# A change to a kernel

A Trainium2 kernel in raw Bass. Each change is traced through the code before it is run; then its result is given, and at the end why.

## The inputs

From the reference program:

~~~python
kernel_name = 'mk_gnn_resnorm_d2_gnn_r64_2c0baa'
~~~

The reference program's inputs, by name, type and shape:

~~~text
x: float32 [50000, 128]
src: int32 [12500]
dst: int32 [12500]
edge_attr_128: float32 [12500, 128]
L0_gnn_W_self0: float32 [128, 128]
L0_gnn_W_neigh0: float32 [128, 128]
L0_gnn_b0: float32 [128]
L0_gnn_W_self1: float32 [128, 128]
L0_gnn_W_neigh1: float32 [128, 128]
L0_gnn_b1: float32 [128]
L1_gnn_Wq: float32 [128, 512]
L1_gnn_bq: float32 [512]
L1_gnn_Wk: float32 [128, 512]
L1_gnn_bk: float32 [512]
L1_gnn_Wv: float32 [128, 512]
L1_gnn_bv: float32 [512]
L1_gnn_We: float32 [128, 512]
L1_gnn_be: float32 [512]
L1_gnn_Wskip: float32 [128, 512]
L1_gnn_bskip: float32 [512]
L1_gnn_ln_g: float32 [512]
L1_gnn_ln_b: float32 [512]
L1_gnn_Wlin: float32 [512, 128]
L1_gnn_blin: float32 [128]
~~~

## The kernel

This version passes the check below. Parts that the changes do not touch are left out, as marked.

~~~python
from contextlib import ExitStack
import concourse.bass as bass
from concourse import mybir
P = 128
F32 = mybir.dt.float32
BF16 = mybir.dt.bfloat16
I32 = mybir.dt.int32
U16 = mybir.dt.uint16
NOWHERE = 65535
ALU = mybir.AluOpType
ACT = mybir.ActivationFunctionType
AX = mybir.AxisListType
# ... lines 13 to 17 left out
def gnn_kernel(nc, x, src, dst, edge_attr, Ws0, Wn0, b0, Ws1, Wn1, b1, Wq, bq, Wk, bk, Wv, bv, We, be,
               Wskip, bskip, ln_g, ln_b, Wlin, blin, out):
    N, D = x.shape
    E = src.shape[0]
    HC = Wq.shape[1]
    H = HC // D
    SCALE = float(D) ** -0.5
    R = 4
    BLK = R * P
    NBLK = -(-N // BLK)
    NT = -(-E // P)
    TAIL = E - (NT - 1) * P
    TILES = 104
    assert TILES >= NT + 3 and TILES >= NBLK + 3 and D == P and H == 4
# ... lines 32 to 34 left out
    GT, LAG, XT, XD = 7, 10, 12, 20
# ... lines 36 to 41 left out
    with ExitStack() as ctx:
        def sb(name, shape, dt=F32):
            return ctx.enter_context(nc.sbuf_tensor(name, shape, dt))
        def bank(name):
            return ctx.enter_context(nc.psum_tensor(name, [P, 512], F32))
        def sem(name):
            return ctx.enter_context(nc.semaphore(name))
        ident = sb("ident", [P, P])
        dst_row = sb("dst_row", [P, TILES * P], U16)
        Ws0_s, Wn0_s, Ws1_s, Wn1_s = (sb(n, [P, D]) for n in ("Ws0_s", "Wn0_s", "Ws1_s", "Wn1_s"))
        Wv_s, We_s, Wskip_s = (sb(n, [P, HC]) for n in ("Wv_s", "We_s", "Wskip_s"))
# ... lines 53 to 64 left out
        neg1 = sb("neg1", [P, 1])
# ... lines 66 to 76 left out
        fol = sb("fol", [P, P + 1])
# ... lines 78 to 86 left out
        def carve(n):
            a = carve_at[0]
            carve_at[0] += n
            assert carve_at[0] <= 2 * ROWS * P
# ... lines 91 to 132 left out
        d_ea = [carve(D) for _ in range(4)]
        d_x1s = [carve(D) for _ in range(4)]
        d_x1d = [carve(D) for _ in range(XD)]
        d_xT = [carve(3 * D) for _ in range(XT)]
        d_same = [carve(P) for _ in range(2)]
        d_al, d_at = carve(H * NT), carve(H * NT)
        d_sel = carve(H * TILES)
        d_vex = carve(HC)
        d_on = [carve(HC) for _ in range(4)]
        d_onT = carve(HC)
        d_junk = carve(BLK)
        d_x1c = [carve(D) for _ in range(4)]
        d_z = [carve(D) for _ in range(2)]
        d_e, d_t = carve(D), carve(D)
        d_w = [carve(D) for _ in range(2)]
        d_out = [carve(D) for _ in range(4)]
        scr = [carve(4) for _ in range(8)]
        d_st, d_st2 = carve(6), carve(6)
        d_mv2 = [carve(2) for _ in range(2)]
        d_nm, d_nm2 = ([carve(1) for _ in range(2)] for _ in range(2))
        d_lw, d_lw2, d_rs2 = (carve(1) for _ in range(3))
        g_fol, g_msk = (carve(-(-NT // GT) * (P + 1)) for _ in range(2))
        g_f, g_m, g_d, g_ex, g_den, g_r, g_at = (carve(P) for _ in range(7))
# ... lines 156 to 164 left out
        def head_tail(t, at):
            return t.rearrange("p (h c) -> p h c", h=H)[:, :, at]
# ... lines 167 to 172 left out
        d_ve = [t[:] for t in c_ve]
# ... lines 174 to 184 left out
        steps, phase_scope = {}, [None]
        def step(name):
            if name not in steps:
                steps[name] = phase_scope[0].enter_context(nc.semaphore(name))
            return steps[name]
# ... lines 190 to 220 left out
        def dma_ve(k):
            return step(f"dma_ve{k}")
# ... lines 223 to 262 left out
        def setup_pool(g):
# ... lines 264 to 267 left out
            g.memset(ident[:], 0.0).then_inc(s_sg, 1)
            g.wait_ge(s_sg, 2)
            g.affine_select(out=ident[:], in_=ident[:], compare_op=ALU.not_equal, fill=1.0, base=0,
# ... lines 271 to 281 left out
            g.memset(neg1[:], -1.0)
# ... lines 283 to 285 left out
        pm = {n: i + 1 for i, n in enumerate(
            ["vcol", "ends", "idx", "s", "sum", "q", "k", "e", "GM", "cl", "skip", "v", "tot", "A", "Be", "rows"])}
        vm = {n: i + 1 for i, n in enumerate(
            ["init", "cast", "rep1", "sc", "C", "vcol", "idx0", "ends", "mean", "cen", "bke", "share", "s", "q", "k",
             "ws1c", "idx1", "split", "deg", "GM", "cl", "rows"])}
        am = {n: i + 1 for i, n in enumerate(["wg", "s", "q", "k", "e", "skip", "v", "A", "Be"])}
        def setup_act(act):
# ... lines 293 to 312 left out
            ld(Wv_s[:], Wv)
# ... lines 314 to 317 left out
            def heads_plus(o, b, at):
                for h in range(H):
                    t = act.activation(o[:, h, :], pb[b][:, h * P:(h + 1) * P], ACT.Identity,
                                       bias=col_s[:, at + h:at + h + 1])
# ... lines 322 to 324 left out
            for h in range(H):
                t = act.activation(Wg_s[:, h, :], set_wlin[:, h, :], ACT.Copy, scale=vcol[:, 22 + h:23 + h])
# ... lines 327 to 334 left out
            act.activation(set_eT.rearrange("p h d -> p (h d)"), pb[3][:], ACT.Copy).then_inc(s_sa, 1)
            p("skip")
            act.activation(Wskip_s[:], pb[6][:], ACT.Copy).then_inc(s_sa, 1)
            p("v")
            act.activation(Wv_s[:], pb[4][:], ACT.Copy).then_inc(s_sa, 1)
            p("A")
            act.activation(Aqk_s[:], pb[1][:], ACT.Copy).then_inc(s_sa, 1)
            p("Be")
            act.activation(Aqe_s[:], pb[2][:], ACT.Copy).then_inc(s_sa, 1)
        def setup_pe(pe):
# ... lines 345 to 348 left out
            def four_heads(b, m):
                for h in range(H):
                    t = pe.transpose(pb[b][:, h * P:(h + 1) * P], m[:, h * P:(h + 1) * P], ident[:])
# ... lines 352 to 359 left out
            pe.transpose(pb[0][:, 0:P], vrow, ident[:]).then_inc(s_sp, 1)
            w("rep1")
            pe.transpose(pb[7][:, 0:P], rows_f[:, 0, P - 1:P].to_broadcast([P, P]), ident[:]).then_inc(s_sp, 1)
            for c in range(3):
                t = pe.transpose(pb[5][:, c * P:(c + 1) * P], rows_f[:, c, :], ident[:])
# ... lines 365 to 385 left out
            pe.matmul(pb[4][:], C_s[:], Wv_s[:]).then_inc(s_sp, 1)
            w("split")
            for c, at in ((0, 1), (1, 0)):
                pe.matmul(pb[5][:, 3 * P + c:3 * P + c + 1], split_T[:, at:at + P], fwd[:, P - 1:P], start=True, stop=False)
                t = pe.matmul(pb[5][:, 3 * P + c:3 * P + c + 1], split_H[:, at:at + P], bwd[:, 0:1], start=False, stop=True)
# ... lines 391 to 400 left out
            pe.transpose(pb[5][:, 0:P], rows_f[:, 3, :], ident[:])
            pe.transpose(pb[5][:, P:2 * P], rows_f[:, 4, :], ident[:]).then_inc(s_sp, 1)
        def setup_dve(v):
            count = [0]
            def d(name, ins):
                ins.then_inc(s_sv, 1)
                count[0] += 1
                assert vm[name] == count[0], name
# ... lines 409 to 415 left out
            v.memset(fol[:, P:P + 1], 0.0)
# ... lines 417 to 435 left out
            v.tensor_reduce(col_s[:, 0:1], Wskip_s[:], AX.X, ALU.add)
# ... lines 437 to 441 left out
            d("C", v.tensor_scalar(C_s[:], ident[:], 1.0 / D, None, ALU.subtract))
# ... lines 443 to 452 left out
            d("mean", v.tensor_reduce(col_s[:, 1:2], pb[6][:, 0:H], AX.X, ALU.add))
# ... lines 454 to 462 left out
            def bias_less_mean(n, b, at, bias):
                p(n)
                v.tensor_reduce(col_s[:, at:at + 4], pb[b][:].rearrange("p (h d) -> p h d", h=H), AX.X, ALU.add)
                v.drain()
                d(n, v.scalar_tensor_tensor(out=col_s[:, at + 4:at + 8], in0=col_s[:, at:at + 4], scalar=-1.0 / D,
                                            in1=vshare[:, bias:bias + 4], op0=ALU.mult, op1=ALU.add))
# ... lines 469 to 472 left out
            v.tensor_reduce(col_s[:, 0:1], Ws1_s[:], AX.X, ALU.add)
# ... lines 474 to 481 left out
            v.tensor_copy(fol[:, 0:P], follows[:, 0:P])
# ... lines 483 to 584 left out
        def b_pe(pe):
            credit(pe, "b_pxT b_pmg b_ph b_px1T b_py")
            with pe.Fori(0, TILES // 4) as i:
                for u in range(4):
# ... lines 589 to 591 left out
                    for r in range(R):
                        t = pe.transpose(PT[:, r * P:(r + 1) * P], b_x[u][:, r * D:(r + 1) * D], ident[:])
# ... lines 594 to 603 left out
                    for r in range(R):
                        t = pe.transpose(PT[:, r * P:(r + 1) * P], b_x1[(u - 2) % 4][:, r * D:(r + 1) * D], ident[:])
# ... lines 606 to 618 left out
        def rows_out(act, u, r):
            return act.activation(b_o[u % 2][:, r * D:(r + 1) * D], b_w[u % 2][:, r * D:(r + 1) * D],
                                  ACT.Identity, scale=brs3[:, r:r + 1], bias=b_nm3[:, r:r + 1])
        def b_act(act):
            credit(act, "b_xT b_x1T b_h1 b_x1 b_o b_e b_ln b_rs")
            with act.Fori(0, TILES // 4) as i:
                for u in range(4):
# ... lines 626 to 628 left out
                    act.activation(b_xT[u % 2], PT[:], ACT.Identity, bias=vcol[:, 1:2]).then_inc(step("b_xT"), 1)
                    act.wait_ge(step("b_z"), made(B_LAG, "b_z", it, 4))
                    act.wait_ge(step("b_t"), freed(B_LAG, "b_t", it, 4, 1))
                    act.activation(b_e, b_z[u % 2], ACT.Exp, bias=neg1[:, 0:1]).then_inc(step("b_e"), 1)
# ... lines 633 to 638 left out
                    act.activation(b_x1T, PT[:], ACT.Copy).then_inc(step("b_x1T"), 1)
                    act.wait_ge(step("b_ph"), made(B_LAG, "b_ph", it, 0))
                    act.wait_ge(step("b_py"), freed(B_LAG, "b_py", it, 0, 1))
                    act.activation(b_h1T, PH[:], ACT.Relu, bias=b0x[:, 0:1]).then_inc(step("b_h1"), 1)
# ... lines 643 to 647 left out
                    act.activation(b_ln, mv(b_mv)[:, :, 1], ACT.Ln, bias=eps[:, 0:1]).then_inc(step("b_ln"), 1)
# ... lines 649 to 651 left out
                    act.activation(b_rs, b_ln, ACT.Exp, scale=-0.5).then_inc(step("b_rs"), 1)
# ... lines 653 to 655 left out
                    for r in range(R):
                        t = act.activation(b_x1[(u - 1) % 4][:, r * D:(r + 1) * D], PY[(u - 1) % 2][:, r * D:(r + 1) * D],
                                           ACT.Copy, bias=1.0, scale=brs1[:, r:r + 1])
                    t.then_inc(step("b_x1"), 1)
        def b_dve(v):
            credit(v, "b_z b_bn1 b_bn2 b_nm3 b_var b_vs b_s1 b_s2 b_t b_w")
            with v.Fori(0, TILES // 4) as i:
                for u in range(4):
# ... lines 664 to 673 left out
                    for r in range(R):
                        t = v.bn_stats(b_st[:, 6 * r:6 * r + 6], b_w[(u - 5) % 2][:, r * D:(r + 1) * D])
# ... lines 676 to 679 left out
                    for r in range(R):
                        t = v.bn_stats(b_st[:, 24 + 6 * r:30 + 6 * r], PY[(u - 1) % 2][:, r * D:(r + 1) * D])
                    t.then_inc(step("b_s1"), 1)
                    wait_apart(v, step("b_s2"), turn_end(it))
                    for r in range(R):
                        t = v.bn_aggr(b_mv[:, 16 + 2 * r:18 + 2 * r], b_st[:, 6 * r:6 * r + 6])
                    t.then_inc(step("b_bn2"), 1)
                    wait_apart(v, step("b_s1"), turn_end(it))
                    for r in range(R):
                        t = v.bn_aggr(b_mv[:, 2 * r:2 * r + 2], b_st[:, 24 + 6 * r:30 + 6 * r])
# ... lines 690 to 708 left out
        def b_pool(g):
# ... lines 710 to 738 left out
            for it in range(TILES):
                if it % 4 == 0 and it < TILES // 2:
                    at = it // 4 * part
                    g.dma_start(dst_row[:, at:at + part], dst[at:at + part].rearrange("(a n) -> a n", a=1)
# ... lines 743 to 748 left out
                for t in range(2 * it, 2 * it + 2):
                    if t < NT:
                        redirect_rows(idx[:, REP, t:t + 1], idx[:, EID, t:t + 1], t % 4)
                    elif t == NT:
                        redirect_rows(split_i[:], tail_i[:, 1:2], t % 4)
                    elif t >= TILES and t - TILES < NT:
# ... lines 755 to 774 left out
        assert NT % R == 2 and NG * BLK <= SLOTS
        def after(eng, name, j):
            if not isinstance(j, int) or j >= 0:
                eng.wait_ge(step(name), j + 1)
        def after_apart(eng, name, j):
            if not isinstance(j, int) or j >= 0:
                wait_apart(eng, step(name), j + 1)
# ... lines 782 to 802 left out
        def split_means(pe, ph, o):
            after(pe, ph + "_col", LAST)
            pe.transpose(pb[1][:, 0:P], a_colT[:], ident[:])
            pe.transpose(pb[1][:, P:2 * P], a_colH[:], ident[:]).then_inc(step(ph + "_pcol"), 1)
# ... lines 807 to 809 left out
        def split_act(act, ph, o, mT):
            act.wait_ge(step(ph + "_pcol"), 1)
            act.activation(a_colR[:], pb[1][:, 0:2 * P], ACT.Copy).then_inc(step(ph + "_colR"), 1)
            act.wait_ge(step(ph + "_pspl"), 1)
            act.activation(tile_of(mT, NT % R), o, ACT.Copy).then_inc(step(ph + "_spl"), 1)
# ... lines 815 to 844 left out
        def a_act(act):
            for s in range(NG + 1):
                if s >= 1:
                    after(act, "a_ph1d", s - 1)
                    after(act, "a_prow", s - 2)
                    act.activation(a_h1dT[:], pb[6][:], ACT.Relu, bias=vcol[:, 0:1]).then_inc(step("a_h1d"), 1)
                if s < NG:
                    after(act, "a_pxs", s)
                    after(act, "a_ph1s", s - 1)
                    act.activation(a_xsT[:], pb[2][:], ACT.Copy).then_inc(step("a_xsT"), 1)
# ... lines 855 to 858 left out
                    act.activation(a_mnT[:, 0:n], pb[4][:, 0:n], ACT.Copy).then_inc(step("a_mnT"), 1)
                    after(act, "a_pxd", s)
                    act.activation(a_xdT[:], pb[3][:], ACT.Copy).then_inc(step("a_xdT"), 1)
                    if s == LAST:
                        split_act(act, "a", tile_of(pb[4], NT % R), a_mnT[:])
        def a_pe(pe):
            for k in range(4):
                pe.wait_ge(dma_y[k], 16 * len(range(k, NT + 1, 4)))
            for s in range(NG + 1):
                if s < NG:
                    pe.wait_ge(dma_a[s % 4], 16 * sum(min(R, NT - R * q) for q in range(s % 4, s + 1, 4)))
                    after(pe, "a_xsT", s - 1)
                    for r in range(R):
                        t = pe.transpose(tile_of(pb[2], r), a_xs[s % 4][:, r, :], ident[:])
# ... lines 873 to 882 left out
                if s < NG:
                    after(pe, "a_xdT", s - 1)
                    for r in range(R):
                        t = pe.transpose(tile_of(pb[3], r), ypart[:, R * s + r, :], ident[:])
                    t.then_inc(step("a_pxd"), 1)
                if s >= 1:
                    after(pe, "a_rows", s - 2)
                    for r in range(R):
                        t = pe.transpose(tile_of(pb[0], r), tile_of(a_h1dT, r), ident[:])
# ... lines 892 to 938 left out
        def c_pe(pe):
# ... lines 940 to 944 left out
            for s in range(NG + 1):
# ... lines 946 to 954 left out
                if s < NG:
                    pe.wait_ge(dma_ce(s % 2), 16 * loads_of(s))
                    after(pe, "c_eT", s - 1)
                    for r in tiles_of(s):
                        t = pe.transpose(tile_of(TE, r), c_ea[s % 2][:, r, :], ident[:])
# ... lines 960 to 971 left out
        def c_act(act):
            def from_even(s, r):
                if s >= 0 and r in tiles_of(s):
                    attr_out(act, lambda o, i: act.activation(o, i, ACT.Copy), s, r)
            for s in range(NG + 2):
                if s < NG:
# ... lines 978 to 981 left out
                    act.activation(c_mnT[s % 2][:, 0:n], MT[s % 2][:, 0:n], ACT.Copy).then_inc(step("c_mnT"), 1)
# ... lines 983 to 986 left out
                if s < NG:
                    after(act, "c_pea", s)
                    after(act, "c_pve1", (R * (s - 1)) // 2 - 1)
                    act.activation(c_eT[s % 2][:].rearrange("p r d -> p (r d)")[:, 0:n], TE[:, 0:n],
                                   ACT.Copy).then_inc(step("c_eT"), 1)
                if s >= 2:
                    j = s - 2
                    after(act, "c_bn", j)
                    act.activation(a_st[:, 32:36], mv(a_st[:, 24:32])[:, :, 1], ACT.Ln, bias=eps[:, 0:1]).then_inc(step("c_l"), 1)
                    after(act, "c_l", j)
                    after(act, "c_n0", j - 1)
                    act.activation(a_st[:, 36:40], a_st[:, 32:36], ACT.Exp, scale=-0.5).then_inc(step("c_r"), 1)
                    after(act, "c_nm", j)
                    landed_before(act, dma_cr(j % 2), j // 2)
                    for r in range(R):
                        t = act.activation(a_rows[j % 2][:, r, :], ypart[:, R * j + r, :], ACT.Identity,
                                           scale=a_st[:, 36 + r:37 + r], bias=a_st[:, 40 + r:41 + r])
# ... lines 1004 to 1006 left out
        def c_dve(v):
# ... lines 1008 to 1011 left out
            for s in range(NG + 2):
# ... lines 1013 to 1026 left out
                if 1 <= s <= NG:
# ... lines 1028 to 1031 left out
                    for r in range(R):
                        t = v.bn_stats(c_stat[j % 2][:, 6 * r:6 * r + 6], ypart[:, R * j + r, :])
                    t.then_inc(step("c_st"), 1)
                    after_apart(v, "c_st", j)
                    after_apart(v, "c_l", j - 1)
                    for r in range(R):
                        t = v.bn_aggr(a_st[:, 24 + 2 * r:26 + 2 * r], c_stat[j % 2][:, 6 * r:6 * r + 6])
# ... lines 1039 to 1043 left out
        def c_sync(sp):
            def load(s):
# ... lines 1046 to 1049 left out
                else:
                    for r in tiles_of(s):
                        at = s * BLK + r * P
                        n = min(P, E - at)
                        sp.dma_start(c_ea[s % 2][0:n, r, :], edge_attr[at:at + n, :]).then_inc(dma_ce(s % 2), 16)
# ... lines 1055 to 1072 left out
                    after(sp, "c_x1", j)
                    sp.dma_start(x1_tab[N + j * BLK:N + (j + 1) * BLK, :].rearrange("(r p) d -> p r d", p=P),
                                 a_rows[j % 2][:]).then_inc(dma_cr(j % 2), 16)
                attr_rows(s - 1, 2)
                attr_rows(s - 1, 3)
            for k in range(2):
                sp.wait_ge(dma_cr(k), 16 * len(range(k, NG, 2)))
            for k in range(VR):
                sp.wait_ge(dma_vs(k), 16 * len(range(k, NT, VR)))
        TB, OTB, PB, GB, VB, OB0, OB1, LB = pb
        OB = (OB0, OB1)
        LY = LB[:, 0:D]
        MEAN, VAR, RS = 0, 1, 2
        def hs(t, h):
# ... lines 1087 to 1092 stand in the diff
            return live(j) and (j % GT == GT - 1 or j == NT - 1)
        def rows_in(g):
            return H * min(GT, NT - GT * g)
        def saves(k, c, step_, skip):
            return len([j for j in range(k, c + 1, step_) if j != skip]) if c >= k else 0
        def saved(eng, queues, n, c):
            if c >= 0:
                k = c % n
                eng.wait_ge(queues[k], 16 * (saves(k, c, n, NT - 1) + saves(k, c, n, 0)))
        def d_sync(sp):
            def load(j):
                after(sp, "d_pT", j - 4)
                n = min(P, E - j * P)
                sp.dma_start(d_ea[j % 4][0:n, :], edge_attr[j * P:j * P + n, :]).then_inc(dma_ea[j % 4], 16)
            def load_values(j):
                after(sp, "d_vs", j - 4)
                sp.dma_start(d_ve[j % 4], ve_tab[j * P:(j + 1) * P, :]).then_inc(dma_ve(j % 4), 16)
            def save(c):
                after(sp, "d_on", c)
                if c < NT - 1:
                    sp.dma_start(f_T[c:c + 1, :], d_on[c % 4][P - 1:P, :]).then_inc(dma_co[c % 4], 16)
                    sp.dma_start(f_s[c:c + 1, 0:4], scr[c % 8][P - 1:P, :]).then_inc(dma_cs[c % 8], 16)
                if c > 0:
                    sp.dma_start(f_H[c - 1:c, :], d_on[c % 4][0:1, :]).then_inc(dma_co[c % 4], 16)
                    sp.dma_start(f_s[c - 1:c, 4:8], scr[c % 8][0:1, :]).then_inc(dma_cs[c % 8], 16)
# ... lines 1118 to 1120 left out
            for it in range(D_TURNS):
                c = it - LAG - 1
                if live(it + 3):
                    load(it + 3)
                if live(it - LAG + 3):
                    load_values(it - LAG + 3)
                if c == 0:
                    sp.wait_ge(step("f_init"), 1)
                if live(c):
                    save(c)
                if ends_group(it - 4):
                    g = (it - 4) // GT
                    n = rows_in(g)
                    after(sp, "g_cut", g)
                    sp.dma_start(cut_m[H * GT * g:H * GT * g + n, :], g_cut[g % 2][0:n, :]).then_inc(dma_gc[g % 2], 16)
                if it == NT + 4:
                    for k in range(2):
                        sp.wait_ge(dma_gc[k], 16 * len(range(k, GROUPS, 2)))
# ... lines 1139 to 1142 left out
        def d_pool(g):
            def gather(j):
                after(g, "d_pT", j - 4)
                after(g, "d_al", j - XD)
                after(g, "d_x1c", j - XD)
                after(g, "d_w", j - XD)
                for a, o, q in ((0, d_x1s[j % 4], dma_xs[j % 4]), (1, d_x1d[j % XD], dma_xd[j % 4])):
# ... lines 1150 to 1154 left out
            for it in range(D_TURNS):
                if live(it + 2):
                    gather(it + 2)
                if live(it - LAG):
                    j = it - LAG
                    g.wait_ge(dma_xd[j % 4], 16 * (j // 4 + 1))
                    after(g, "d_z", j - 4)
                    g.tensor_tensor(d_x1c[j % 4], d_x1d[j % XD], cl[:], ALU.add).then_inc(step("d_x1c"), 1)
                if live(it - LAG - 3):
                    j = it - LAG - 3
                    after(g, "d_o2", j)
                    g.indirect_dma_start(out=out, out_offset=bass.IndirectOffsetOnAxis(ap=idx[:, REP, j:j + 1], axis=0),
                                         in_=d_out[j % 4], in_offset=None, bounds_check=N - 1,
                                         oob_is_err=False).then_inc(dma_o[j % 4], 16)
                if it == NT:
                    g.wait_ge(dma_fx, 16)
                    g.tensor_tensor(f_x1c, f_x1, cl[:], ALU.add).then_inc(step("f_x1c"), 1)
            g.wait_ge(step("f_out"), 1)
            g.indirect_dma_start(out=out, out_offset=bass.IndirectOffsetOnAxis(ap=split_i[:], axis=0),
                                 in_=f_out, in_offset=None, bounds_check=N - 1, oob_is_err=False).then_inc(dma_fo, 16)
            for u in range(4):
                g.wait_ge(dma_o[u], 16 * len(range(u, NT, 4)))
            g.wait_ge(dma_fo, 16)
        FOL = ((VB, 0), (VB, 1), (VB, 2), (OB0, 0), (OB0, 1), (OB0, 2), (OB1, 0), (OB1, 1), (OB1, 2), (OTB, 0), (OTB, 1),
               (OTB, 2), (LB, 0), (LB, 1))
# ... lines 1180 to 1208 stand in the diff
                    after(pe, "g_row", g)
                    pe.transpose(GB[:, 2 * P:2 * P + n], g_at[0:n, :], ident[0:n, 0:n]).then_inc(step("g_pat"), 1)
                if live(b):
                    after(pe, "d_on", b - 2)
                    pe.matmul(OB[b % 2][:], X(b, 1), Wskip_s[:], start=True, stop=False)
                if ends_group(a - 1):
                    g = (a - 1) // GT
                    n = rows_in(g)
                    after(pe, "d_al", a - 1)
                    after(pe, "g_at", g - 1)
                    pe.transpose(GB[0:n, 0:P], d_al[:, H * GT * g:H * GT * g + n], ident[:]).then_inc(step("g_pal"), 1)
                if live(a):
# ... lines 1221 to 1238 stand in the diff
                    for h in range(H):
                        t = pe.matmul(LY, hs(d_onT, h), Wg_s[:, h, :], start=(h == 0), stop=(h == H - 1))
                    t.then_inc(step("d_pY"), 1)
                if it == NT + 6:
                    pe.wait_ge(step("f_mc"), 1)
                    after(pe, "g_at", GROUPS - 1)
                    for h in range(H):
                        t = pe.transpose(hs(GB, h), f_mc[:, h:h + 1].to_broadcast([P, P]), ident[:])
                    t.then_inc(step("f_pa"), 1)
                if it == NT + 8:
                    pe.wait_ge(step("f_w"), 1)
                    pe.matmul(GB[:, 0:H], f_same, f_w[:, 0:H], start=True, stop=False)
                    pe.matmul(GB[:, 0:H], f_same, f_w[:, H:2 * H], start=False, stop=True).then_inc(step("f_pL"), 1)
            pe.wait_ge(step("f_vT"), 1)
            pe.matmul(VB[:], f_same, f_vT, start=True, stop=False)
            pe.wait_ge(step("f_vH"), 1)
            pe.matmul(VB[:], f_same, f_vH, start=False, stop=True).then_inc(step("f_pN"), 1)
            pe.wait_ge(step("f_on"), 1)
            for h in range(H):
                t = pe.transpose(hs(OTB, h), hs(f_on, h), ident[:])
            t.then_inc(step("f_pO"), 1)
            pe.wait_ge(step("f_onT"), 1)
            after(pe, "d_z", NT - 1)
            for h in range(H):
# ... lines 1263 to 1268 stand in the diff
                    after(act, "d_pT", a)
                    after(act, "d_pN", a - XT)
                    act.activation(d_xT[a % XT], TB[:, 0:3 * P], ACT.Copy).then_inc(step("d_xT"), 1)
                if ends_group(a - 2):
                    g = (a - 2) // GT
                    n = rows_in(g)
                    after(act, "g_sub", g)
                    act.activation(g_ex[0:n, :], g_d[0:n, :], ACT.Exp).then_inc(step("g_ex"), 1)
                if ends_group(a - 3):
                    g = (a - 3) // GT
# ... lines 1279 to 1306 stand in the diff
                    act.activation(d_onT, OTB[:], ACT.Copy).then_inc(step("d_onT"), 1)
                if live(d):
                    after(act, "d_bn2", d)
                    act.activation(d_lw2, d_mv2[d % 2][:, 1:2], ACT.Ln, bias=eps[:, 0:1]).then_inc(step("d_ln2"), 1)
                    after(act, "d_ln2", d)
                    act.activation(d_rs2, d_lw2, ACT.Exp, scale=-0.5).then_inc(step("d_rs2"), 1)
                if it == NT + 7:
                    act.wait_ge(step("f_d"), 1)
                    act.activation(f_e, f_d, ACT.Exp).then_inc(step("f_e"), 1)
                if live(d):
                    after(act, "d_nm2", d)
                    landed_before(act, dma_o[d % 4], d // 4)
                    act.activation(d_out[d % 4], d_w[d % 2], ACT.Identity, scale=d_rs2,
                                   bias=d_nm2[d % 2]).then_inc(step("d_o2"), 1)
                if ends_group(a - 3):
                    g = (a - 3) // GT
                    n = rows_in(g)
                    after(act, "g_log", g)
                    act.activation(g_at[0:n, :], g_d[0:n, :], ACT.Exp).then_inc(step("g_row"), 1)
                if live(b):
                    after(act, "d_bn", b)
                    act.activation(d_lw, scr[b % 8][:, VAR:VAR + 1], ACT.Ln, bias=eps[:, 0:1]).then_inc(step("d_ln"), 1)
                    after(act, "d_ln", b)
                    act.activation(scr[b % 8][:, RS:RS + 1], d_lw, ACT.Exp, scale=-0.5).then_inc(step("d_rs"), 1)
            act.wait_ge(step("f_sw"), 1)
            for h in range(H):
                t = act.activation(hs(f_vT, h), hs(f_T, h), ACT.Identity, scale=f_sw[:, h:h + 1], bias=f_mw[:, h:h + 1])
            t.then_inc(step("f_vT"), 1)
            act.wait_ge(step("f_bn"), 1)
            act.activation(f_lw, f_mv[:, 1:2], ACT.Ln, bias=eps[:, 0:1]).then_inc(step("f_ln"), 1)
            act.wait_ge(step("f_ln"), 1)
            act.activation(f_rs, f_lw, ACT.Exp, scale=-0.5).then_inc(step("f_rs"), 1)
            act.wait_ge(step("f_nm"), 1)
            act.activation(f_on, VB[:], ACT.Identity, scale=f_rs, bias=f_nm).then_inc(step("f_on"), 1)
            act.wait_ge(step("f_pO"), 1)
            act.activation(f_onT, OTB[:], ACT.Copy).then_inc(step("f_onT"), 1)
            act.wait_ge(step("f_z"), 1)
            act.activation(f_z1, f_z, ACT.Exp, bias=neg1[:, 0:1]).then_inc(step("f_z1"), 1)
            act.wait_ge(step("f_bn2"), 1)
            act.activation(f_lw2, f_mv2[:, 1:2], ACT.Ln, bias=eps[:, 0:1]).then_inc(step("f_ln2"), 1)
            act.wait_ge(step("f_ln2"), 1)
            act.activation(f_rs2, f_lw2, ACT.Exp, scale=-0.5).then_inc(step("f_rs2"), 1)
            act.wait_ge(step("f_nm2"), 1)
            act.activation(f_out, f_sum, ACT.Identity, scale=f_rs2, bias=f_nm2).then_inc(step("f_out"), 1)
        def logits(v, a, h):
            return v.tensor_tensor_reduce(hs(d_junk, h), hs(PB, h), d_x1d[a % XD], SCALE, zero[:, 0:1],
                                          ALU.mult, ALU.add, d_al[:, H * a + h:H * a + h + 1])
        def d_dve(v):
            ends_row = dst_row[:].rearrange("p (t e) -> p t e", e=P)[:, :, P - 1]
            v.tensor_copy(d_sel.rearrange("p (t h) -> p t h", h=H),
                          ident[:, 0:TILES].rearrange("p (t a) -> p t a", a=1).to_broadcast([P, TILES, H])
                          ).then_inc(step("g_sel"), 1)
            for t in (f_T, f_H, f_same, f_neg):
                v.memset(t, 0.0)
            for t in (f_s, f_mt, f_mh):
                v.memset(t, 1.0)
# ... lines 1363 to 1369 stand in the diff
                v.tensor_copy(g_fol[0:n, 3 * k * (P + 1):3 * k * (P + 1) + w], b[0:n, 0:w])
                v.tensor_scalar(g_msk[0:n, 3 * k * (P + 1):3 * k * (P + 1) + w], b[0:n, 0:w], 1.0, BIG, ALU.subtract,
                                ALU.mult).then_inc(step("g_fol"), 1)
            def follow(t, g, n, fwd):
                row = t[0:n, g * (P + 1):(g + 1) * (P + 1)]
                return row[:, 0:P] if fwd else row[:, 1:P + 1][:, ::-1]
            def maxima(g, n):
                after(v, "g_pal", g)
                v.tensor_tensor_scan(g_f[0:n, :], follow(g_msk, g, n, True), GB[0:n, 0:P], 0.0, ALU.add,
                                     ALU.max).then_inc(step("g_f"), 1)
            def below(g, n):
                after(v, "g_f", g)
                v.tensor_tensor_scan(g_m[0:n, ::-1], follow(g_msk, g, n, False), g_f[0:n, ::-1], 0.0, ALU.add,
# ... lines 1383 to 1385 left out
                v.tensor_tensor(g_d[0:n, :], GB[0:n, 0:P], g_m[0:n, :], ALU.subtract).then_inc(step("g_sub"), 1)
            def sums(g, n):
                after(v, "g_ex", g)
                v.tensor_tensor_scan(g_f[0:n, :], follow(g_fol, g, n, True), g_ex[0:n, :], 0.0, ALU.mult,
                                     ALU.add).then_inc(step("g_s"), 1)
            def whole(g, n):
                after(v, "g_s", g)
                v.tensor_tensor_scan(g_den[0:n, ::-1], follow(g_fol, g, n, False), g_f[0:n, ::-1], 0.0, ALU.mult,
                                     ALU.max).then_inc(step("g_den"), 1)
            def ends_of(g, n):
                landed_before(v, dma_gc[g % 2], g // 2)
                v.tensor_copy(g_cut[g % 2][0:n, 0:2], g_m[0:n, 0:P:P - 1])
                v.tensor_copy(g_cut[g % 2][0:n, 2:4], g_den[0:n, 0:P:P - 1]).then_inc(step("g_cut"), 1)
# ... lines 1399 to 1421 stand in the diff
                    sums((a - 2) // GT, rows_in((a - 2) // GT))
                if ends_group(a - 3):
                    shares((a - 3) // GT, rows_in((a - 3) // GT))
                if live(d):
                    after(v, "d_e", d)
                    v.scalar_tensor_tensor(out=d_t, in0=d_e, scalar=1.0, in1=d_z[d % 2], op0=ALU.min,
                                           op1=ALU.max).then_inc(step("d_t"), 1)
                    after(v, "d_t", d)
                    after(v, "d_o2", d - 2)
                    v.tensor_tensor(d_w[d % 2], d_t, d_x1d[d % XD], ALU.add).then_inc(step("d_w"), 1)
                    after(v, "d_w", d)
                    v.bn_stats(d_st2, d_w[d % 2]).then_inc(step("d_s2"), 1)
                    after_apart(v, "d_s2", d)
                    v.bn_aggr(d_mv2[d % 2], d_st2).then_inc(step("d_bn2"), 1)
                if live(a):
# ... lines 1437 to 1442 stand in the diff
                                           op1=ALU.mult).then_inc(step("d_nm2"), 1)
                if live(a):
# ... lines 1445 to 1457 stand in the diff
                    whole((a - 2) // GT, rows_in((a - 2) // GT))
                if ends_group(a - 3):
                    ends_of((a - 3) // GT, rows_in((a - 3) // GT))
                if it == NT + 5:
                    v.wait_ge(dma_f, 32)
                    v.tensor_scalar(f_m[:, 0:H], head_tail(f_mt, 1), cut[:, 4:5], None, ALU.add)
                    v.tensor_scalar(f_m[:, H:2 * H], head_tail(f_mh, 0), cut[:, 3:4], None, ALU.add)
                    v.drain()
                    v.tensor_tensor(f_mc[:, 0:H], f_m[:, 0:H], f_m[:, H:2 * H], ALU.max).then_inc(step("f_mc"), 1)
                if it == NT + 7:
                    v.wait_ge(step("f_pa"), 1)
                    for h in range(H):
                        v.tensor_tensor_reduce(f_junk[:, h * P:h * P + TILES], GB[:, h * P:h * P + TILES],
# ... lines 1471 to 1478 left out
                if it == NT + 9:
                    v.wait_ge(step("f_pL"), 1)
                    v.tensor_scalar(f_rd[:, 0:H], GB[:, 0:H], 0.5, None, ALU.max)
# ... lines 1482 to 1486 left out
            for k in range(4):
                saved(v, dma_co, 4, NT - 1 - (NT - 1 - k) % 4)
            for k in range(8):
                saved(v, dma_cs, 8, NT - 1 - (NT - 1 - k) % 8)
            for i, at in enumerate((0, 4)):
                v.reciprocal(f_std[:, i:i + 1], f_s[:, at + RS:at + RS + 1])
                v.tensor_scalar(f_mw[:, H * i:H * i + H], f_wn[:, H * i:H * i + H], f_s[:, at + MEAN:at + MEAN + 1], None, ALU.mult)
# ... lines 1494 to 1498 left out
            for h in range(H):
                t = v.tensor_scalar(hs(f_vH, h), hs(f_H, h), f_sw[:, H + h:H + h + 1], f_mw[:, H + h:H + h + 1],
# ... lines 1501 to 1503 left out
            v.bn_stats(f_st, VB[:])
            v.drain()
            v.bn_aggr(f_mv, f_st).then_inc(step("f_bn"), 1)
            v.wait_ge(step("f_rs"), 1)
            v.scalar_tensor_tensor(out=f_nm, in0=f_mv[:, 0:1], scalar=-1.0, in1=f_rs, op0=ALU.mult,
                                   op1=ALU.mult).then_inc(step("f_nm"), 1)
            v.wait_ge(step("f_pY"), 1)
            v.wait_ge(step("f_x1c"), 1)
            v.tensor_tensor(f_z, LY, f_x1c, ALU.add).then_inc(step("f_z"), 1)
            v.wait_ge(step("f_z1"), 1)
            v.scalar_tensor_tensor(out=f_t, in0=f_z1, scalar=1.0, in1=f_z, op0=ALU.min, op1=ALU.max)
            v.drain()
            v.tensor_tensor(f_sum, f_t, f_x1, ALU.add)
            v.drain()
            v.bn_stats(f_st2, f_sum)
            v.drain()
            v.bn_aggr(f_mv2, f_st2).then_inc(step("f_bn2"), 1)
# ... lines 1521 to 1527 stand in the diff
                with nc.Block() as block:
                    block.sync(sync)
                    block.gpsimd(pool)
# ... lines 1531 to 1545 stand in the diff
        'L1_gnn_blin']
_OUTS = [((50000, 128), 'float32')]
def kernel(**inputs):
    import numpy as _np
    import concourse.bacc as _bacc
    from concourse import mybir as _mybir
    from concourse.bass_utils import run_bass_kernel_spmd as _run
    nc = _bacc.Bacc("TRN2", target_bir_lowering=False, num_devices=1)
    arrays, args = {}, []
    for name in _INS:
        a = _np.ascontiguousarray(inputs[name])
        arrays[f"in_{name}_dram"] = a
        args.append(nc.dram_tensor(f"in_{name}_dram", a.shape, _mybir.dt.from_np(a.dtype), kind="ExternalInput").ap())
    for i, (shape, dtype) in enumerate(_OUTS):
# ... lines 1560 to 1564 left out
~~~

## The check

Each version is built for the chip and then run in the instruction-level simulator with its race detector on. The run must end, and the outputs must be finite and agree with the reference within bounds. A version can fail by a data race, a semaphore race, a deadlock, NaN or inf, wrong values, a read of memory that it has not written, or a refusal by the build. The simulator fills memory that was never written with NaN and refuses most reads of bytes that still belong to an earlier tile.

## Change 1, to the kernel above

~~~diff
--- before.py
+++ after.py
@@ -1087,6 +1087,8 @@
             return t[:, h * D:(h + 1) * D]
         D_TURNS = NT + LAG + 3
         GROUPS = -(-NT // GT)
+        RUNS = -(-GROUPS // 3)
+        assert RUNS < GT < LAG
         def live(j):
             return 0 <= j < NT
         def ends_group(j):
@@ -1180,29 +1182,45 @@
         def d_pe(pe):
             def X(b, a):
                 return d_xT[b % XT][:, a * D:(a + 1) * D]
-            pe.wait_ge(step("g_sel"), 1)
-            for g in range(GROUPS):
-                b, at = FOL[g]
-                n = rows_in(g) // H
-                t = pe.matmul(b[0:H * n, at * (P + 1):(at + 1) * (P + 1)],
-                              d_sel[:, H * GT * g:H * GT * g + H * n], fol[:], start=True, stop=True)
-                if at == 2 or g == GROUPS - 1:
-                    t.then_inc(step("g_pfol"), 1)
+            def run_rows(k):
+                if k == 0:
+                    pe.wait_ge(step("g_sel"), 1)
+                for g in range(3 * k, min(3 * k + 3, GROUPS)):
+                    b, at = FOL[g]
+                    n = rows_in(g) // H
+                    t = pe.matmul(b[0:H * n, at * (P + 1):(at + 1) * (P + 1)],
+                                  d_sel[:, H * GT * g:H * GT * g + H * n], fol[:], start=True, stop=True)
+                t.then_inc(step("g_pfol"), 1)
+            def values(b):
+                after(pe, "d_vex", b - 1)
+                pe.matmul(VB[:], X(b, 0), Wv_s[:], start=True, stop=True).then_inc(step("d_pV"), 1)
+            def turned(c):
+                after(pe, "d_on", c)
+                after(pe, "d_onT", c - 1)
+                for h in range(H):
+                    t = pe.transpose(hs(OTB, h), hs(d_on[c % 4], h), ident[:])
+                t.then_inc(step("d_pO"), 1)
+            def new_tile(a):
+                pe.wait_ge(dma_xs[a % 4], 16 * (a // 4 + 1))
+                pe.wait_ge(dma_xd[a % 4], 16 * (a // 4 + 1))
+                pe.wait_ge(dma_ea[a % 4], 16 * (a // 4 + 1))
+                after(pe, "d_xT", a - 1)
+                for i, s_ in enumerate((d_x1s[a % 4], d_x1d[a % XD], d_ea[a % 4])):
+                    t = pe.transpose(TB[:, i * P:(i + 1) * P], s_, ident[:])
+                t.then_inc(step("d_pT"), 1)
             for it in range(D_TURNS):
                 a, b, c = it, it - LAG, it - LAG - 1
-                if live(a):
-                    pe.wait_ge(dma_xs[a % 4], 16 * (a // 4 + 1))
-                    pe.wait_ge(dma_xd[a % 4], 16 * (a // 4 + 1))
-                    pe.wait_ge(dma_ea[a % 4], 16 * (a // 4 + 1))
-                    after(pe, "d_xT", a - 1)
-                    for i, s_ in enumerate((d_x1s[a % 4], d_x1d[a % XD], d_ea[a % 4])):
-                        t = pe.transpose(TB[:, i * P:(i + 1) * P], s_, ident[:])
-                    t.then_inc(step("d_pT"), 1)
-                if live(b):
+                if a == 0:
+                    run_rows(0)
+                    new_tile(0)
+                if a < LAG:
+                    new_tile(a + 1)
+                elif a > LAG and live(a):
+                    new_tile(a)
+                if live(b) and a < NT:
                     if b == 0:
-                        pe.wait_ge(step("g_fol"), 5)
-                    after(pe, "d_vex", b - 1)
-                    pe.matmul(VB[:], X(b, 0), Wv_s[:], start=True, stop=True).then_inc(step("d_pV"), 1)
+                        pe.wait_ge(step("g_fol"), RUNS)
+                    values(b)
                 if ends_group(a - 4):
                     g = (a - 4) // GT
                     n = rows_in(g)
@@ -1221,18 +1239,20 @@
                     after(pe, "d_xT", a)
                     after(pe, "d_al", a - 1)
                     pe.matmul(PB[:], X(a, 0), Aqk_s[:], start=True, stop=False)
-                if live(c):
-                    after(pe, "d_on", c)
-                    after(pe, "d_onT", c - 1)
-                    for h in range(H):
-                        t = pe.transpose(hs(OTB, h), hs(d_on[c % 4], h), ident[:])
-                    t.then_inc(step("d_pO"), 1)
+                if live(c) and a < NT:
+                    turned(c)
                 if live(a):
                     pe.matmul(PB[:], X(a, 2), Aqe_s[:], start=False, stop=True).then_inc(step("d_pP"), 1)
+                if 1 <= a < RUNS:
+                    run_rows(a)
                 if live(b):
                     after(pe, "d_same", b)
                     after(pe, "d_vex", b)
                     pe.matmul(OB[b % 2][:], d_same[b % 2], d_vex, start=False, stop=True).then_inc(step("d_pN"), 1)
+                if live(c) and a >= NT:
+                    turned(c)
+                if live(b + 1) and a >= NT - 1:
+                    values(b + 1)
                 if live(c):
                     after(pe, "d_onT", c)
                     after(pe, "d_z", c - 1)
@@ -1263,6 +1283,27 @@
                 t = pe.matmul(LY, hs(f_onT, h), Wg_s[:, h, :], start=(h == 0), stop=(h == H - 1))
             t.then_inc(step("f_pY"), 1)
         def d_act(act):
+            def weighted(b):
+                after(act, "g_at", b // GT)
+                after(act, "d_vs", b)
+                after(act, "d_pN", b - 1)
+                for h in range(H):
+                    t = act.activation(hs(d_vex, h), hs(VB, h), ACT.Copy, scale=d_at[:, H * b + h:H * b + h + 1])
+                t.then_inc(step("d_vex"), 1)
+            def shares_back(g):
+                n = rows_in(g)
+                after(act, "g_pat", g)
+                act.activation(d_at[:, H * GT * g:H * GT * g + n], GB[:, 2 * P:2 * P + n], ACT.Copy).then_inc(step("g_at"), 1)
+            def normalised(c):
+                after(act, "d_nm", c)
+                after(act, "d_pO", c - 4)
+                saved(act, dma_co, 4, c - 4)
+                act.activation(d_on[c % 4], OB[c % 2][:], ACT.Identity, scale=scr[c % 8][:, RS:RS + 1],
+                               bias=d_nm[c % 2]).then_inc(step("d_on"), 1)
+            def exponential(d):
+                after(act, "d_z", d)
+                after(act, "d_t", d - 1)
+                act.activation(d_e, d_z[d % 2], ACT.Exp, bias=neg1[:, 0:1]).then_inc(step("d_e"), 1)
             for it in range(D_TURNS):
                 a, b, c, d = it, it - LAG, it - LAG - 1, it - LAG - 2
                 if live(a):
@@ -1279,28 +1320,20 @@
                     n = rows_in(g)
                     after(act, "g_den", g)
                     act.activation(g_r[0:n, :], g_den[0:n, :], ACT.Ln).then_inc(step("g_ln"), 1)
+                if ends_group(a - 4) and a >= NT:
+                    shares_back((a - 4) // GT)
+                if live(b) and a >= NT:
+                    weighted(b)
+                if live(d) and a >= NT:
+                    exponential(d)
                 if live(c):
-                    after(act, "d_nm", c)
-                    after(act, "d_pO", c - 4)
-                    saved(act, dma_co, 4, c - 4)
-                    act.activation(d_on[c % 4], OB[c % 2][:], ACT.Identity, scale=scr[c % 8][:, RS:RS + 1],
-                                   bias=d_nm[c % 2]).then_inc(step("d_on"), 1)
-                if live(d):
-                    after(act, "d_z", d)
-                    after(act, "d_t", d - 1)
-                    act.activation(d_e, d_z[d % 2], ACT.Exp, bias=neg1[:, 0:1]).then_inc(step("d_e"), 1)
-                if ends_group(a - 4):
-                    g = (a - 4) // GT
-                    n = rows_in(g)
-                    after(act, "g_pat", g)
-                    act.activation(d_at[:, H * GT * g:H * GT * g + n], GB[:, 2 * P:2 * P + n], ACT.Copy).then_inc(step("g_at"), 1)
-                if live(b):
-                    after(act, "g_at", b // GT)
-                    after(act, "d_vs", b)
-                    after(act, "d_pN", b - 1)
-                    for h in range(H):
-                        t = act.activation(hs(d_vex, h), hs(VB, h), ACT.Copy, scale=d_at[:, H * b + h:H * b + h + 1])
-                    t.then_inc(step("d_vex"), 1)
+                    normalised(c)
+                if live(d) and a < NT:
+                    exponential(d)
+                if ends_group(a - 4) and a < NT:
+                    shares_back((a - 4) // GT)
+                if live(b) and a < NT:
+                    weighted(b)
                 if live(c):
                     after(act, "d_pO", c)
                     after(act, "d_pY", c - 1)
@@ -1363,7 +1396,7 @@
             v.drain()
             v.tensor_scalar(f_same[:, 0:TILES], ends_row, cut[:, 0:1], cut[:, 1:2], ALU.is_equal, ALU.mult)
             v.tensor_scalar(f_neg[:, 0:TILES], ends_row, cut[:, 0:1], -BIG, ALU.not_equal, ALU.mult).then_inc(step("f_init"), 1)
-            for k in range(-(-GROUPS // 3)):
+            def run_tables(k):
                 b, n, groups = FOL[3 * k][0], rows_in(3 * k), min(3, GROUPS - 3 * k)
                 w = groups * (P + 1)
                 after(v, "g_pfol", k)
@@ -1399,23 +1432,34 @@
             def shares(g, n):
                 after(v, "g_ln", g)
                 v.tensor_tensor(g_d[0:n, :], g_d[0:n, :], g_r[0:n, :], ALU.subtract).then_inc(step("g_log"), 1)
+            def value_sum(b):
+                after(v, "d_pV", b)
+                v.wait_ge(dma_ve(b % 4), 16 * (b // 4 + 1))
+                v.tensor_tensor(VB[:], VB[:], d_ve[b % 4], ALU.add).then_inc(step("d_vs"), 1)
+            def row_stats(b):
+                after(v, "d_pN", b)
+                v.bn_stats(d_st, OB[b % 2][:]).then_inc(step("d_s1"), 1)
+                if b >= 8:
+                    saved(v, dma_cs, 8, b - 8)
+                after_apart(v, "d_s1", b)
+                v.bn_aggr(scr[b % 8][:, MEAN:MEAN + 2], d_st).then_inc(step("d_bn"), 1)
             for it in range(D_TURNS):
                 a, b, c, d = it, it - LAG, it - LAG - 1, it - LAG - 2
+                if live(b) and a >= NT:
+                    value_sum(b)
+                if live(c):
+                    after(v, "d_rs", c)
+                    v.scalar_tensor_tensor(out=d_nm[c % 2], in0=scr[c % 8][:, MEAN:MEAN + 1], scalar=-1.0,
+                                           in1=scr[c % 8][:, RS:RS + 1], op0=ALU.mult, op1=ALU.mult).then_inc(step("d_nm"), 1)
                 if live(d):
                     after(v, "d_pY", d)
                     after(v, "d_x1c", d)
                     v.tensor_tensor(d_z[d % 2], LY, d_x1c[d % 4], ALU.add).then_inc(step("d_z"), 1)
+                if live(b) and a < NT:
+                    value_sum(b)
                 if live(b):
                     v.tensor_scalar(d_same[b % 2], dst_row[:, b * P:(b + 1) * P], dst_f[:, b + 1:b + 2], None,
                                     ALU.is_equal).then_inc(step("d_same"), 1)
-                if live(c):
-                    after(v, "d_rs", c)
-                    v.scalar_tensor_tensor(out=d_nm[c % 2], in0=scr[c % 8][:, MEAN:MEAN + 1], scalar=-1.0,
-                                           in1=scr[c % 8][:, RS:RS + 1], op0=ALU.mult, op1=ALU.mult).then_inc(step("d_nm"), 1)
-                if live(b):
-                    after(v, "d_pV", b)
-                    v.wait_ge(dma_ve(b % 4), 16 * (b // 4 + 1))
-                    v.tensor_tensor(VB[:], VB[:], d_ve[b % 4], ALU.add).then_inc(step("d_vs"), 1)
                 if ends_group(a - 1):
                     maxima((a - 1) // GT, rows_in((a - 1) // GT))
                 if ends_group(a - 2):
@@ -1437,6 +1481,8 @@
                     after(v, "d_pP", a)
                     for h in range(H // 2):
                         logits(v, a, h)
+                if live(b) and a >= NT:
+                    row_stats(b)
                 if live(d):
                     after(v, "d_rs2", d)
                     v.scalar_tensor_tensor(out=d_nm2[d % 2], in0=d_mv2[d % 2][:, 0:1], scalar=-1.0, in1=d_rs2, op0=ALU.mult,
@@ -1445,13 +1491,10 @@
                     for h in range(H // 2, H):
                         t = logits(v, a, h)
                     t.then_inc(step("d_al"), 1)
-                if live(b):
-                    after(v, "d_pN", b)
-                    v.bn_stats(d_st, OB[b % 2][:]).then_inc(step("d_s1"), 1)
-                    if b >= 8:
-                        saved(v, dma_cs, 8, b - 8)
-                    after_apart(v, "d_s1", b)
-                    v.bn_aggr(scr[b % 8][:, MEAN:MEAN + 2], d_st).then_inc(step("d_bn"), 1)
+                if live(b) and a < NT:
+                    row_stats(b)
+                if a < RUNS:
+                    run_tables(a)
                 if ends_group(a - 1):
                     below((a - 1) // GT, rows_in((a - 1) // GT))
                 if ends_group(a - 2):
@@ -1521,7 +1564,7 @@
             v.wait_ge(step("f_rs2"), 1)
             v.scalar_tensor_tensor(out=f_nm2, in0=f_mv2[:, 0:1], scalar=-1.0, in1=f_rs2, op0=ALU.mult,
                                    op1=ALU.mult).then_inc(step("f_nm2"), 1)
-        def phase(sync, pool, pe, act, dve):
+        def phase(sync, pool, pe, act, dve, again=True):
             with ExitStack() as scope:
                 phase_scope[0] = scope
                 steps.clear()
@@ -1531,15 +1574,18 @@
                     block.tensor(pe)
                     block.scalar(act)
                     block.vector(dve)
-                for s in steps.values():
-                    nc.gpsimd.sem_clear(s)
-                nc.all_engine_barrier()
+                if again:
+                    used = sorted(s.num for s in steps.values())
+                    firsts = [n for n in used if n - 1 not in used]
+                    for n, m in zip(firsts, [n + 1 for n in used if n + 1 not in used]):
+                        nc.gpsimd.sem_clear(range(n, m))
+                    nc.all_engine_barrier()
         phase(setup_sync, setup_pool, setup_pe, setup_act, setup_dve)
         assert {n: len(c) for n, c in counts.items()} == LOADS
         phase(b_sync, b_pool, b_pe, b_act, b_dve)
         phase(a_sync, a_pool, a_pe, a_act, a_dve)
         phase(c_sync, c_pool, c_pe, c_act, c_dve)
-        phase(d_sync, d_pool, d_pe, d_act, d_dve)
+        phase(d_sync, d_pool, d_pe, d_act, d_dve, again=False)
 _INS = ['x', 'src', 'dst', 'edge_attr_128', 'L0_gnn_W_self0', 'L0_gnn_W_neigh0', 'L0_gnn_b0', 'L0_gnn_W_self1',
         'L0_gnn_W_neigh1', 'L0_gnn_b1', 'L1_gnn_Wq', 'L1_gnn_bq', 'L1_gnn_Wk', 'L1_gnn_bk', 'L1_gnn_Wv', 'L1_gnn_bv',
         'L1_gnn_We', 'L1_gnn_be', 'L1_gnn_Wskip', 'L1_gnn_bskip', 'L1_gnn_ln_g', 'L1_gnn_ln_b', 'L1_gnn_Wlin',
~~~

### Trace

1. The diff, in order.
   - `RUNS` and `assert RUNS < GT < LAG` are added.
   - `d_pe`: the table matmuls into VB, OB0, OB1, OTB and LB are split into `run_rows(k)`. Tile transposes into TB move one turn ahead for a < LAG. The waits for `g_fol` become RUNS. In the tail, `values` and `turned` move.
   - `d_act`: four bodies become helpers and take a new order when a >= NT.
   - `d_dve`: `run_tables(k)` is spread over turns. `d_nm` moves before `d_z`, and `value_sum` before `d_same`. In the tail, `value_sum` and `row_stats` come earlier.
   - `phase`: clears are grouped in ranges, and the last phase has none.

2. Constants. The old wait `g_fol` 5 equals ceil(GROUPS/3), FOL has 14 places and NT % 4 == 2, so GROUPS is 13 or 14 and RUNS is 5. The assert reads 5 < 7 < 10 and holds. NT = 98 is used below (NT must be among 86, 90, 94, 98), giving GROUPS 14 and D_TURNS 111.

3. Are all table rows produced once? `run_rows(0)` runs at a = 0, and `1 <= a < RUNS` gives 1 to 4. The groups are 0-2, 3-5, 6-8, 9-11 and 12-13, with one `g_pfol` each. This matches the old rule `at == 2 or g == GROUPS - 1`. DVE calls `run_tables(0..4)` and waits for k+1. PE reaches `run_rows(a)` after `after(pe, "d_al", a - 1)`, which DVE raises in turn a-1 ahead of its own `run_tables(a-1)`. No cycle arises.

4. Can a table bank be overwritten before DVE has copied it? VB is next written by `values(0)` at a = 10, behind `pe.wait_ge(step("g_fol"), RUNS)`. OB0, OB1, OTB and LB are first used later on the PE queue than that wait. TB, PB and GB, used in turns 0 to 9, hold no tables. A bank collision between PE and DVE is excluded because each run has its own bank and each copy waits for `g_pfol`.

5. Are the tables ready for the scans? `maxima(0)` runs at a = 7 and the last `run_tables(4)` at a = 4. Same-engine order alone is not enough to read a fresh result on VectorE, as the Trainium skill's page on VectorE states. Here `maxima` waits for `g_pal`, which PE raises after `d_al(6)`, incremented by a DVE instruction later than every table copy. Many instructions lie between, and the chain returns to DVE.

6. Tile coverage on PE. Turn 0 does 0 and 1, turns 1 to 9 do 2 to 10, turn 10 does none (`elif a > LAG` is false), and turn 11 does 11. Every tile to 97 is done once, so the `d_pT` count keeps its meaning. TB reuse: `new_tile(a+1)` waits for `d_xT(a)`, made by ACT at the head of turn a, which needs only `d_pT(a)` and, later, `d_pN(a - XT)`.

7. Does the look-ahead starve? Turn 9 needs tile 10. The pool gathers it at its turn 8 after `d_pT(6)`, and sync loads it at turn 7. Sync's first `g_cut` wait is at turn 10, for group 0 produced by DVE in turn 9. ACT turn 8 waits for `g_sub(0)` only after its `d_xT(8)`. The call that makes `g_sub` is in part left out (1383-1385), but its placement is untouched. From ACT, PE turn 8 needs just `d_xT(8)` for `new_tile(9)`, so this moves.

8. DVE head order. Old `d_nm(c)` stood behind `d_z(c-1)`, whose wait for `d_pY(c-1)` also protected the two-slot `d_nm`. Is slot c%2 still free? Its last reader is `d_on(c-2)`. In the preceding turn DVE ran `d_z(c-2)` behind `d_pY(c-2)`. PE raises that after `d_onT(c-2)`, which follows `d_pO(c-2)`, which follows `d_on(c-2)`. For c = 2 that is d = 0 in turn 12. The slot is free, and reads of `scr` sit behind `d_rs(c)`.

9. `d_same[b % 2]` is rewritten after its PE reader `d_pN(b-2)`, which `row_stats(b-2)` already awaited. `d_z[d % 2]` was last read by `d_e(d-2)`, awaited through `after(v, "d_e", d)` two turns before. `value_sum(b)` for a < NT waits for `d_pV(b)`, which PE issues before it asks for `d_same(b)`, so the exchange cannot lock.

10. Coverage of `values`. At a = 10..97 it handles b = 0..87. At a = 97 the late call gives 88, and at a = 98 gives 89, until a = 106 gives 97. At a = 107 `live(98)` is false. Each late call waits for `d_vex(b)`, already met by the preceding `d_pN(b)`, so VB is no longer being read. The `X(b+1, 0)` slot is protected by `d_pN(a - XT)`.

11. Tail turn a = 98, b = 88, c = 87, d = 86.
    - DVE: `value_sum(88)` has `d_pV` from PE turn 97. `d_nm(87)` has `d_rs(87)` from ACT turn 97. `d_z(86)` has `d_pY(86)`.
    - ACT: `weighted(88)` waits for `d_vs(88)` and `d_pN(87)`, then `exponential(86)`, then `normalised(87)`; all are available.
    - PE: `X(b,1)` into OB0 waits for `d_on(86)`, done in turn 97. `g_pal(13)` has `d_al(97)`, so DVE's `maxima(13)` proceeds. Then `d_pN(88)`, `turned(87)`, `values(89)`, and LY after `d_onT(87)` and `d_z(86)`.
    - DVE: `d_t(86)` needs `d_e(86)`, which ACT issues after `weighted`. `row_stats(88)` needs `d_pN(88)`, dependent on `d_same` and `d_vex` besides waits already met. `d_nm2` follows `d_rs2`. ACT waits for `d_nm2` later than the work feeding `d_pN`. No circle.

12. Last group's shares: `ends_group(97)` with a = 101. ACT's `shares_back(13)` waits for `g_pat(13)`, which PE issues once `g_row(13)` from ACT turn 100 is in. `weighted(91)`, the first tile of group 13, follows and waits for `g_at`. The order is right. Turns 99 and 100 use `g_ex` and `g_ln` at the head of ACT turns, as before.

13. Side work: at NT+7 ACT waits for `f_d` before `d_nm2(d)`. DVE must reach its end of turn first; that passes `row_stats(95)` (`d_pN`, fed before ACT's `f_e`) and `d_nm2` (`d_rs2`, also before `f_e`). Met. At NT+6 PE overwrites GB after `g_at(13)`. The closing writes to VB and OTB come after PE has seen `d_vex(97)` and `d_onT(97)`.

14. `scr[b % 8]` keeps the `saved(v, dma_cs, 8, b - 8)` wait inside `row_stats`. `d_on` keeps `saved(act, dma_co, 4, c - 4)`. No removed block lost a wait.

15. Semaphore clears: `firsts` holds numbers without a predecessor, the second list numbers after a run's end. Both are ascending, so zip gives half-open ranges covering exactly `used`. The barrier remains whenever a phase follows. After the last phase no later wait exists to see stale values. That the clear accepts a range is not shown in printed lines; the Trainium skill does not say, and nothing printed speaks against it.

16. Weighing: no fault was found. The riskiest access is the earlier `d_nm[c % 2]` write, closed by the preceding turn's `after(v, "d_pY", d)`. The tail order was the deadlock candidate and runs free. The forecast is a pass, with slight doubt over the range clear and the unprinted helpers.

Verdict before the run: it passes the check (chance of passing: 90 in 100).

### Result

The version passed the check.

## Why change 1 passed

A near version deadlocked:

~~~text
DeadlockException: Deadlock detected!
simulate(): machine quiescent with 10 timeline(s) still parked — deadlock:
  Core 0: ACT waits for an instruction of its own.
  The program has branches, so an instruction said to be still to come may never run.
  Core 0: ACT is stuck at I-15854 (EventSemaphore, just before kernel.py:1291): g_at (Sem215) is 13 and must be >= 14. ACT I-15867 (Activation, kernel.py:1331) would add 1, but comes 9 instructions after this wait, on the same engine.
[cut]
~~~

From that version to this one:

~~~diff
--- before.py
+++ after.py
@@ -1291,4 +1291,8 @@
                     t = act.activation(hs(d_vex, h), hs(VB, h), ACT.Copy, scale=d_at[:, H * b + h:H * b + h + 1])
                 t.then_inc(step("d_vex"), 1)
+            def shares_back(g):
+                n = rows_in(g)
+                after(act, "g_pat", g)
+                act.activation(d_at[:, H * GT * g:H * GT * g + n], GB[:, 2 * P:2 * P + n], ACT.Copy).then_inc(step("g_at"), 1)
             def normalised(c):
                 after(act, "d_nm", c)
@@ -1317,4 +1321,6 @@
                     after(act, "g_den", g)
                     act.activation(g_r[0:n, :], g_den[0:n, :], ACT.Ln).then_inc(step("g_ln"), 1)
+                if ends_group(a - 4) and a >= NT:
+                    shares_back((a - 4) // GT)
                 if live(b) and a >= NT:
                     weighted(b)
@@ -1325,9 +1331,6 @@
                 if live(d) and a < NT:
                     exponential(d)
-                if ends_group(a - 4):
-                    g = (a - 4) // GT
-                    n = rows_in(g)
-                    after(act, "g_pat", g)
-                    act.activation(d_at[:, H * GT * g:H * GT * g + n], GB[:, 2 * P:2 * P + n], ACT.Copy).then_inc(step("g_at"), 1)
+                if ends_group(a - 4) and a < NT:
+                    shares_back((a - 4) // GT)
                 if live(b) and a < NT:
                     weighted(b)
~~~

The tail reorder could most easily have broken in the turn where ACT starts the last group. The message asks for `g_at` >= 14, so there are 14 groups. Its blocked add sits later in the same ACT turn, which places `ends_group(a - 4)` and b = 91 together: NT = 98 and a = 101. There `weighted(91)` runs `after(act, "g_at", b // GT)`, with 91 // 7 = 13, so it needs `g_at` >= 14. That 14th increment comes from `shares_back(13)`, also due at a = 101. `if ends_group(a - 4) and a >= NT: shares_back((a - 4) // GT)` stands above the tail `weighted(b)`, so ACT makes the increment before it waits.

The near version kept the copy under `if ends_group(a - 4):` below the moved `weighted(b)`. ACT stopped at I-15854 with `g_at` at 13, while its own I-15867 would have added 1, nine instructions later in the same stream. The deciding rule comes from the message and the code: an engine blocked on a wait never reaches a later increment in its own stream. Before the change, the `g_at` copy also stood directly above the `d_vex` block.

The simulator showed both outcomes; neither was run on a chip.

The trace in hindsight. The forecast was right. Step 12 decided it: a = 101, `shares_back(13)` first, then `weighted(91)`, the first tile of group 13. Its numbers recount correctly. Step 2 only assumed NT = 98; the near version's message confirms it.

Step 9 is false where it says "`d_z[d % 2]` was last read by `d_e(d-2)`". `d_t(d-2)` reads it later through `in1=d_z[d % 2]`; `d_w(d-2)` waits for that on DVE with `after(v, "d_t", d)`, so the slot is still free.

Step 16 names `d_nm` as the riskiest access and the tail order as the deadlock candidate; the near version deadlocked in that tail order, at the `g_at` copy, which step 12 had closed. Step 7 rested partly on left-out lines for `g_sub`. The pass settles step 15's doubt that the clear accepts a range, for this build and simulator.

To carry over. When blocks of one engine's stream are reordered for a loop's tail, find the turn where a wait first needs the last group's increment, and check that the instruction making it stands earlier in that same stream.
